# A change to a kernel

A Trainium2 kernel in Tile for eight cores. Each change is traced through the code before it is run; then its result is given, and at the end why.

## The inputs

From the reference program:

~~~python
kernel_name = 'mk_flamingo_gated_d1_seqx_r8_4635b0'
~~~

The reference program's inputs, by name, type and shape, before any split over the cores:

~~~text
x: bfloat16 [4, 256, 128]
ctx_1024: bfloat16 [4, 256, 128]
g_xattn: bfloat16 [1]
g_ffn: bfloat16 [1]
L0_xattn_igate_w: bfloat16 [8, 384]
L0_xattn_igate_b: bfloat16 [8]
L0_xattn_fgate_w: bfloat16 [8, 384]
L0_xattn_fgate_b: bfloat16 [8]
L0_xattn_ln_scale: bfloat16 [128]
L0_ffn_switch_w: bfloat16 [128, 8]
L0_ffn_switch_b: bfloat16 [8]
L0_ffn_w1: bfloat16 [8, 128, 512]
L0_ffn_b1: bfloat16 [8, 512]
L0_ffn_w2: bfloat16 [8, 512, 128]
L0_ffn_b2: bfloat16 [8, 128]
~~~

## The kernel

This version passes the check below.

~~~python
import numpy as np
import ml_dtypes
from concourse import bass, mybir
AF = mybir.ActivationFunctionType
ALU = mybir.AluOpType
AX = mybir.AxisListType
ET = mybir.EngineType
BF = mybir.dt.bfloat16
FH = mybir.dt.float16
F32 = mybir.dt.float32
P = 128
NH = 8
DH = 16
NEG = -1e30
OFF = -float(2.0 ** 99)
QS = 16.0
GRP = [list(range(8))]
def input_shard_spec():
    return {
        "x": (("core_a", "core_b"), None, None),
        "ctx_1024": (("core_a", "core_b"), None, None),
    }
def _const_a():
    i = np.arange(P)
    cols = [
        np.where(i[:, None] <= i[None, :], 0.0, NEG),
        np.repeat((i[:, None] // DH == np.arange(NH)[None, :]) * (0.25 / QS), DH + 1, axis=1),
        ((i[:, None] // DH) % 4 == np.arange(4)[None, :]) * (0.25 / QS),
        np.repeat(np.arange(8)[None, :], P, 0),
    ]
    return np.concatenate(cols, axis=1).astype(ml_dtypes.bfloat16)
def kernel(tc, ins, outs):
    nc = tc.nc
    out = outs[0]
    blob_a = nc.inline_tensor(_const_a(), name="blob_a")
    V, S, G, T = nc.vector, nc.scalar, nc.gpsimd, nc.tensor
    order = tc.manual_schedule(engines={ET.PE, ET.DVE, ET.Activation, ET.Pool, ET.SP})
    with tc.sbuf_pool(name="sb", bufs=1) as sb, tc.psum_pool(name="pa", bufs=1) as pa, order:
        def t(shape, dt, name):
            return sb.tile(shape, dt, name=name)
        X2 = t([P, 2, P], BF, "X2")
        C2 = t([P, 2, P], BF, "C2")
        Xo = t([P, P], BF, "Xo")
        Co = t([P, P], BF, "Co")
        FBr = t([P, 1], F32, "FBr")
        CA = t([P, blob_a.shape[1]], BF, "CA")
        W = t([16, 3, P], BF, "W")
        w1 = t([P, 8, 512], BF, "w1")
        w2 = t([P, 8, 4, P], BF, "w2")
        LNS = t([P, P], BF, "LNS")
        GG = t([P, 2], BF, "GG")
        sw = t([P, 8], BF, "sw")
        gbp = t([P, 16], BF, "gbp")
        swp = t([P, 8], BF, "swp")
        b1 = t([P, 512], BF, "b1")
        b2 = t([P, P], BF, "b2")
        ohT = t([P, P], BF, "ohT")
        ohp = t([P, P], BF, "ohp")
        Ib = t([P, P], BF, "Ib")
        Ih = t([P, P], FH, "Ih")
        Iq = t([P, P], FH, "Iq")
        If = t([P, P], F32, "If")
        Uf = t([P, P], F32, "Uf")
        Lf = t([P, P], F32, "Lf")
        zb = t([P, 512], BF, "zb")
        zl = t([P, P], BF, "zl")
        zf = t([P, P], F32, "zf")
        onf = t([P, P], F32, "onf")
        nof = t([P, P], F32, "nof")
        on = t([P, P], BF, "on")
        FBt = t([P, 2], F32, "FBt")
        gP = t([P, 8], F32, "gP")
        pI = t([40, 8], BF, "pI")
        nI = t([40, 8], BF, "nI")
        pH = t([40, P], BF, "pH")
        nH = t([40, P], BF, "nH")
        MT = CA[:, 0:128]
        BD = CA[:, 128:264]
        HM = CA[:, 264:268]
        iota = CA[:, 268:276]
        Ahl = t([40, P], BF, "Ahl")
        Mb = t([40, P], BF, "Mb")
        AEb = t([40, 1], BF, "AEb")
        dA = t([40, 8], BF, "dA")
        vO = t([P, 8, DH + 1], FH, "vO")
        vP1 = t([P, 8, DH + 1], BF, "vP1")
        vP = t([P, 8, DH + 1], FH, "vP")
        chalf = t([P, 2], F32, "chalf")
        S.preload_act_table(AF.Softplus)
        nc.sync.dma_start(out=X2[:], in_=ins["x"][0].rearrange("(j p) d -> p j d", p=P))
        G.dma_start(out=W[0:8], in_=ins["L0_xattn_igate_w"].rearrange("h (a d) -> h a d", a=3))
        nc.sync.dma_start(out=C2[:], in_=ins["ctx_1024"][0].rearrange("(j p) d -> p j d", p=P))
        nc.sync.dma_start(out=W[8:16], in_=ins["L0_xattn_fgate_w"].rearrange("h (a d) -> h a d", a=3))
        V.memset(zb[:], 0.0)
        V.memset(gbp[:], 0.0)
        V.memset(zf[:], 0.0)
        V.memset(onf[:], 1.0)
        V.memset(nof[:], -1.0)
        V.memset(on[:], 1.0)
        V.memset(chalf[:], -0.5)
        V.memset(b1[:], 0.0)
        V.memset(b2[:], 0.0)
        V.memset(ohp[:], 0.0)
        V.memset(ohp[:, 8:9], 1.0)
        V.memset(FBt[:, 0:1], OFF)
        V.memset(FBt[:, 1:2], 0.0)
        G.affine_select(out=Ib[:], in_=zb[:, 0:P], pattern=[[-1, P]], compare_op=ALU.not_equal, fill=1.0,
                        base=0, channel_multiplier=1)
        nc.sync.dma_start(out=gbp[0:1, 0:8], in_=ins["L0_xattn_igate_b"][:].unsqueeze(0))
        nc.sync.dma_start(out=gbp[0:1, 8:16], in_=ins["L0_xattn_fgate_b"][:].unsqueeze(0))
        nc.sync.dma_start(out=CA[:], in_=blob_a[:, :])
        G.affine_select(out=If[:], in_=zf[:], pattern=[[-1, P]], compare_op=ALU.not_equal, fill=1.0,
                        base=0, channel_multiplier=1)
        G.affine_select(out=Lf[:], in_=nof[:], pattern=[[-1, P]], compare_op=ALU.is_gt, fill=0.0,
                        base=0, channel_multiplier=1)
        G.affine_select(out=Uf[:], in_=onf[:], pattern=[[1, P]], compare_op=ALU.is_ge, fill=0.0,
                        base=0, channel_multiplier=-1)
        rG = G.snap(G.partition_id() % 2)
        G.tensor_copy(out=FBr[:], in_=FBt[:, bass.ds(rG, 1)])
        nc.sync.dma_start(out=GG[:, 0:1], in_=ins["g_xattn"][:].unsqueeze(0).to_broadcast([P, 1]))
        nc.sync.dma_start(out=GG[:, 1:2], in_=ins["g_ffn"][:].unsqueeze(0).to_broadcast([P, 1]))
        nc.sync.dma_start(out=LNS[:], in_=ins["L0_xattn_ln_scale"][:].unsqueeze(0).to_broadcast([P, P]))
        V.memset(swp[:], 0.0)
        V.memset(Mb[:], 0.0)
        V.memset(Ahl[:], 0.0)
        V.memset(pI[:], 0.0)
        V.memset(AEb[:], 0.0)
        V.memset(dA[:], 0.0)
        V.memset(vO[:, :, DH:DH + 1], 1.0)
        V.memset(vP1[:, :, DH:DH + 1], 1.0)
        nc.sync.dma_start(out=w1[:], in_=ins["L0_ffn_w1"].rearrange("e d f -> d e f"))
        nc.sync.dma_start(out=b2[0:8], in_=ins["L0_ffn_b2"][:, :])
        nc.sync.dma_start(out=b1[0:8], in_=ins["L0_ffn_b1"][:, :])
        nc.sync.dma_start(out=sw[:], in_=ins["L0_ffn_switch_w"][:, :])
        nc.sync.dma_start(out=swp[0:1], in_=ins["L0_ffn_switch_b"][:].unsqueeze(0))
        nc.sync.dma_start(out=w2[:], in_=ins["L0_ffn_w2"].rearrange("e (p c) d -> p e c d", c=4))
        trash = pa.tile([P, 512], F32, name="trash", tag="b7")
        def fill(n, w=512):
            for _ in range(n):
                T.matmul(trash[:, 0:w], zb[:, 0:P], zb[:, 0:w], start=True, stop=True)
        fill(4)
        fill(1, 128)
        st = t([P, 2, 6], F32, "st")
        mv = t([P, 2, 2], F32, "mv")
        rs = t([P, 2], F32, "rs")
        trx = pa.tile([P, 2, P], BF, name="trx", tag="b0")
        trc = pa.tile([P, 2, P], BF, name="trc", tag="b1")
        xT = t([P, 2, P], BF, "xT")
        cT = t([P, 2, P], BF, "cT")
        nm = t([16, 1], BF, "nm")
        junk = t([16, P], F32, "junk")
        wt = pa.tile([P, 2, 16], F32, name="wt", tag="b2")
        wT = t([P, 2, 16], BF, "wT")
        gq = pa.tile([P, 2, 16], F32, name="gq", tag="b3")
        gc = pa.tile([P, 2, 16], F32, name="gc", tag="b4")
        g = t([P, 2, 16], F32, "g")
        ve = t([P, 2], F32, "ve")
        Xs = [X2[:, 0], Xo[:]]
        Cs = [C2[:, 0], Co[:]]
        G.tensor_copy(out=Xo[:].unsqueeze(1), in_=X2[:, bass.ds(rG, 1), :])
        G.tensor_copy(out=Co[:].unsqueeze(1), in_=C2[:, bass.ds(rG, 1), :])
        with nc.allow_low_precision("the row mean only feeds a bf16 weight"):
            S.activation(junk[:], W[:, 0], AF.Identity, scale=-1.0 / P, accum_out=nm[:])
        T.transpose(trx[:, 0], Xs[0], Ib[:])
        fill(1, 256)
        T.transpose(trx[:, 1], Xs[1], Ib[:])
        T.transpose(trc[:, 0], Cs[0], Ib[:])
        fill(1, 128)
        T.transpose(trc[:, 1], Cs[1], Ib[:])
        T.matmul(wt[:, 1], W[:, 1], Ib[0:16, 0:16], start=True, stop=False)
        T.matmul(wt[:, 1], W[:, 2], Ib[0:16, 0:16], start=False, stop=True)
        T.matmul(wt[:, 0], W[:, 0], Ib[0:16, 0:16], start=True, stop=False)
        T.matmul(wt[:, 0], nm[:].to_broadcast([16, P]), Ib[0:16, 0:16], start=False, stop=True)
        fill(1, 384)
        for j in range(2):
            V.bn_stats(st[:, j], Xs[j])
            V.bn_aggr(mv[:, j], st[:, j])
        V.tensor_scalar(ve[:], mv[:, :, 1], 1e-5, None, op0=ALU.add)
        G.tensor_tensor(rs[:], ve[:], chalf[:], op=ALU.pow)
        S.copy(xT[:], trx[:])
        S.copy(wT[:], wt[:])
        V.tensor_copy(out=cT[:], in_=trc[:])
        for j in range(2):
            T.matmul(gc[:, j], on[:], gbp[:], start=True, stop=False)
            T.matmul(gc[:, j], cT[:, j], wT[:, 1], start=False, stop=True)
        for j in range(2):
            T.matmul(gq[:, j], xT[:, j], wT[:, 0], start=True, stop=True)
        V.tensor_scalar(Iq[:], Ib[:], QS, None, op0=ALU.mult)
        gqs = t([P, 2, 16], F32, "gqs")
        V.tensor_tensor(gqs[:], gq[:], rs[:].unsqueeze(2).to_broadcast([P, 2, 16]), op=ALU.mult)
        V.tensor_tensor(g[:], gqs[:], gc[:], op=ALU.add)
        sp = t([P, 2, 8], F32, "sp")
        S.activation(sp[:], g[:, :, 8:16], AF.Softplus, scale=-1.0)
        S.preload_act_table_set("natural_log_exp_and_others")
        V.tensor_scalar(gP[:], g[:, 0, 0:8], FBr[:], None, op0=ALU.add)
        xn = t([P, P], FH, "xn")
        V.tensor_scalar(xn[:], Xo[:], mv[:, 1, 0:1], rs[:, 1:2], op0=ALU.subtract, op1=ALU.mult)
        V.tensor_copy(out=pI[0:8], in_=Ib[0:8, 0:8])
        V.tensor_copy(out=pI[32:40], in_=Ib[32:40, 32:40])
        V.tensor_scalar(nI[:], Ib[0:40, 0:8], -1.0, None, op0=ALU.mult)
        V.tensor_copy(out=pH[:].rearrange("p (h d) -> p h d", h=8), in_=pI[:].unsqueeze(2).to_broadcast([40, 8, DH]))
        V.tensor_copy(out=Ih[:], in_=Ib[:])
        V.tensor_scalar(nH[:], pH[:], -1.0, None, op0=ALU.mult)
        kM = t([P, 4, P], FH, "kM")
        Xc = t([P, P], F32, "Xc")
        G.tensor_tensor(kM[:], cT[:, 1].unsqueeze(1).to_broadcast([P, 4, P]),
                        HM.unsqueeze(2).to_broadcast([P, 4, P]), op=ALU.mult)
        G.tensor_copy(out=vO[:, :, 0:DH], in_=Co[:].rearrange("p (h d) -> p h d", h=8))
        G.tensor_copy(out=vP1[:, :, 0:DH], in_=C2[:, 0].rearrange("p (h d) -> p h d", h=8))
        aP = pa.tile([8, P], F32, name="aP", tag="b2")
        aO = pa.tile([8, P], F32, name="aO", tag="b1")
        lds = [pa.tile([P, 4, P], F32, name=f"ld{hh}", tag=f"b{5 + hh}") for hh in range(2)]
        T.matmul(lds[0][:], Ib[:], MT.unsqueeze(1).to_broadcast([P, 4, P]), start=True, stop=False)
        fill(1, 256)
        T.matmul(aO[:], g[:, 1, 0:8], If[:], start=True, stop=False)
        T.matmul(aP[:], gP[:], If[:], start=True, stop=False)
        T.matmul(aP[:], sp[:, 0], Lf[:], start=False, stop=True)
        T.matmul(aO[:], sp[:, 1], Uf[:], start=False, stop=True)
        trq = pa.tile([P, P], F32, name="trq", tag="b0")
        T.matmul(trq[:], xn[:], Iq[:], start=True, stop=True)
        T.matmul(lds[1][:], Ib[:], MT.unsqueeze(1).to_broadcast([P, 4, P]), start=True, stop=False)
        qT = t([P, P], FH, "qT")
        AP_ = t([8, 1], F32, "AP_")
        V.reduce_max(out=AP_[:], in_=aP[:], axis=AX.X)
        V.tensor_copy(out=Ahl[0:8], in_=aO[:])
        V.tensor_tensor_scan(Mb[0:8], zf[0:8], aO[:], AP_[:], op0=ALU.add, op1=ALU.max)
        G.tensor_scalar(dA[0:8], nI[0:8], AP_[:], 0.0, op0=ALU.mult, op1=ALU.add)
        G.tensor_copy(out=AEb[0:8], in_=AP_[:])
        S.copy(qT[:], trq[:])
        V.tensor_tensor(Ahl[32:40], aO[:], Ahl[0:8], op=ALU.subtract)
        qkp = [pa.tile([P, 4, P], F32, name=f"qk{hh}", tag=f"b{3 + hh}") for hh in range(2)]
        ezp = pa.tile([P, 16], F32, name="ezp", tag="b7")
        wz = pa.tile([P, P], F32, name="wz", tag="b2")
        T.matmul(ezp[:, 0:8], Lf[:], sp[:, 0], start=True, stop=False)
        T.matmul(ezp[:, 0:8], If[:], gP[:], start=False, stop=False)
        T.matmul(ezp[:, 0:8], on[0:40, :], dA[:], start=False, stop=True)
        for m in range(4):
            for hh in range(2):
                ps = slice(64 * hh, 64 * hh + 64)
                T.matmul(qkp[hh][:, m], kM[ps, m], qT[ps, :], start=True, stop=True)
        for hh in range(2):
            for h in range(4):
                k = hh * 4 + h
                T.matmul(lds[hh][:, h], nI[:, k:k + 1].to_broadcast([40, P]), Mb[:], start=False, stop=False)
            T.matmul(lds[hh][:].rearrange("p h d -> p (h d)"), Ahl[:],
                     pI[:, hh * 4:hh * 4 + 4].unsqueeze(2).to_broadcast([40, 4, P]), start=False, stop=True)
        T.matmul(wz[:], nH[:], Mb[:], start=True, stop=False)
        T.matmul(wz[:], pH[:], AEb[:].to_broadcast([40, P]), start=False, stop=True)
        ew = t([P, 8], F32, "ew")
        ezn = t([P, 8], F32, "ezn")
        ez = t([P, P], F32, "ez")
        Eb = t([P, 8, P], FH, "Eb")
        Cb = t([P, 8, P], FH, "Cb")
        qks = t([P, 8, P], FH, "qks")
        em = t([P, 8], F32, "em")
        e2 = t([P, 2], F32, "e2")
        e3 = t([P, 2], F32, "e3")
        e4 = t([P, 2], F32, "e4")
        th = t([P, 2], F32, "th")
        gs = t([P, P], F32, "gs")
        stb = t([P, 136], FH, "stb")
        qTw = t([P, P], FH, "qTw")
        num = pa.tile([P, 8, DH + 1], F32, name="num", tag="b1")
        stp = pa.tile([P, 136], F32, name="stp", tag="b0")
        def expq(q):
            S.activation(Eb[:, 2 * q:2 * q + 2], lds[q // 2][:, (q % 2) * 2:(q % 2) * 2 + 2], AF.Exp)
        def mulq(q):
            hs = slice(2 * q, 2 * q + 2)
            V.tensor_tensor(Cb[:, hs], Eb[:, hs], qks[:, hs], op=ALU.mult)
        def pvq(q):
            for h in range(2 * q, 2 * q + 2):
                T.matmul(num[:, h], Cb[:, h], vO[:, h], start=(h == 0), stop=(h == 7))
        S.activation(e2[:], GG[:], AF.Exp, scale=2.0)
        G.tensor_scalar(e3[:], e2[:], 1.0, 0.0, op0=ALU.add, op1=ALU.add)
        S.activation(ew[:], ezp[:, 0:8], AF.Exp)
        S.copy(qks[:, 0:4], qkp[0][:])
        V.tensor_copy(out=qks[:, 4:8], in_=qkp[1][:])
        V.reciprocal(e4[:], e3[:])
        expq(0)
        G.tensor_tensor(vP[:], vP1[:], ew[:].unsqueeze(2).to_broadcast([P, 8, DH + 1]), op=ALU.mult)
        G.tensor_scalar(th[:], e4[:], -2.0, 1.0, op0=ALU.mult, op1=ALU.add)
        G.tensor_scalar(gs[:], LNS[:], th[:, 0:1], 0.0, op0=ALU.mult, op1=ALU.add)
        T.matmul(stp[:], C2[:, 0], vP[:].rearrange("p h d -> p (h d)"), start=True, stop=True)
        T.matmul(ezp[:, 8:16], Uf[:], sp[:, 1], start=True, stop=False)
        T.matmul(ezp[:, 8:16], Mb[:], nI[:], start=False, stop=True)
        mulq(0)
        pvq(0)
        expq(1)
        S.activation(ez[:], wz[:], AF.Exp)
        G.tensor_tensor(qTw[:], qT[:], ez[:], op=ALU.mult)
        V.tensor_tensor(stb[:], stp[:], BD, op=ALU.mult)
        mulq(1)
        pvq(1)
        expq(2)
        mulq(2)
        pvq(2)
        numf = num[:].rearrange("p h d -> p (h d)")
        T.matmul(numf[:, 0:102], qTw[:], stb[:, 0:102], start=False, stop=False)
        T.matmul(numf[:, 102:136], qTw[:], stb[:, 102:136], start=False, stop=False)
        expq(3)
        S.activation(ezn[:], ezp[:, 8:16], AF.Exp)
        G.tensor_scalar(em[:], ezn[:], 1e-6, 0.0, op0=ALU.add, op1=ALU.add)
        mulq(3)
        pvq(3)
        V.tensor_scalar(Xc[:], Xo[:], mv[:, 1, 0:1], None, op0=ALU.subtract)
        dx = t([P, 8], F32, "dx")
        dn = t([P, 8], F32, "dn")
        rn = t([P, 8], F32, "rn")
        hb = t([P, 8, DH], F32, "hb")
        hf = hb[:].rearrange("p h d -> p (h d)")
        den = num[:, :, DH]
        V.scalar_tensor_tensor(dx[:], den, 1e-6, em[:], op0=ALU.add, op1=ALU.max)
        V.scalar_tensor_tensor(dn[:], den, 1e-6, dx[:], op0=ALU.subtract, op1=ALU.max, reverse0=True)
        V.reciprocal(rn[:], dn[:])
        sh = t([P, 2], F32, "sh")
        V.scalar_tensor_tensor(hb[:], num[:, :, 0:DH], 1.0, rn[:].unsqueeze(2).to_broadcast([P, 8, DH]),
                               op0=ALU.mult, op1=ALU.mult, accum_out=sh[:, 0:1])
        def rstd(src, k, n):
            sq = t([P, P], F32, f"sq{n}")
            ss = t([P, 1], F32, f"ss{n}")
            s2 = t([P, 1], F32, f"s2{n}")
            lv = t([P, 1], F32, f"lv{n}")
            rr = t([P, 1], F32, f"rr{n}")
            S.activation(sq[:], src, AF.Square, scale=P ** -0.5, accum_out=ss[:])
            V.tensor_scalar(s2[:], sh[:, k:k + 1], sh[:, k:k + 1], -1e-5 * P * P, op0=ALU.mult, op1=ALU.add)
            S.activation(lv[:], s2[:], AF.Ln, scale=-1.0 / (P * P), bias=ss[:])
            S.activation(rr[:], lv[:], AF.Exp, scale=-0.5)
            return rr
        rr = rstd(hf, 0, "h")
        mh = t([P, 1], F32, "mh")
        hg = t([P, P], F32, "hg")
        x2c = t([P, P], F32, "x2c")
        x2 = t([P, P], F32, "x2")
        V.tensor_scalar(mh[:], sh[:, 0:1], 1.0 / P, None, op0=ALU.mult)
        V.scalar_tensor_tensor(hg[:], hf, mh[:], gs[:], op0=ALU.subtract, op1=ALU.mult)
        V.scalar_tensor_tensor(x2c[:], hg[:], rr[:], Xc[:], op0=ALU.mult, op1=ALU.add, accum_out=sh[:, 1:2])
        r3 = rstd(x2c[:], 1, "x")
        mx = t([P, 1], F32, "mx")
        tf = t([P, P], FH, "tf")
        Ir = t([P, P], FH, "Ir")
        S.preload_act_table(AF.Gelu_apprx_tanh)
        V.tensor_scalar(mx[:], sh[:, 1:2], 1.0 / P, None, op0=ALU.mult)
        V.memset(zl[:], 0.0)
        V.tensor_scalar(tf[:], x2c[:], mx[:], None, op0=ALU.subtract)
        V.tensor_scalar(x2[:], x2c[:], mv[:, 1, 0:1], None, op0=ALU.add)
        V.tensor_scalar(Ir[:], Ih[:], r3[:], None, op0=ALU.mult)
        hps = {}
        def bias1(e, cs=(0, 1, 2, 3)):
            if e not in hps:
                hps[e] = pa.tile([P, 4, P], F32, name=f"hp{e}", tag=f"b{(3, 4, 5, 6, 7, 0, 1, 2)[e]}")
            for c in cs:
                T.matmul(hps[e][:, c], b1[:, c::4], Ib[:, e:e + 1].to_broadcast([P, P]), start=(c == 0),
                         stop=False)
        def fillz(n, w=512):
            for _ in range(n):
                T.matmul(hps[5][:].rearrange("p c t -> p (c t)")[:, 0:w], zl[:], zb[:, 0:w],
                         start=False, stop=False)
        for e in (0, 1, 2, 3, 4, 6, 5):
            bias1(e)
        fillz(2)
        trt = pa.tile([P, P], F32, name="trt", tag="b2")
        T.matmul(trt[:], tf[:], Ir[:], start=True, stop=True)
        fillz(1, 384)
        tT = t([P, P], FH, "tT")
        V.tensor_copy(out=tT[:], in_=trt[:])
        lgt = pa.tile([P, 264], F32, name="lgt", tag="b2")
        lg = lgt[:, 256:264]
        mx8 = t([P, 8], F32, "mx8")
        ix8 = t([P, 8], mybir.dt.uint32, "ix8")
        oh = ohp[:, 0:8]
        dl = t([P, 8], F32, "dl")
        el = t([P, 8], F32, "el")
        se = t([P, 1], F32, "se")
        s1 = t([P, 1], F32, "s1")
        tnh = t([P, 8], F32, "tnh")
        dm = t([P, 8], F32, "dm")
        rd = t([P, 8], F32, "rd")
        cf = t([P, 9], F32, "cf")
        ob = t([P, P], BF, "ob")
        seen = t([P, 8], F32, "seen")
        ges = {}
        def w1_bank(e):
            for c in range(4):
                T.matmul(hps[e][:, c], w1[:, e, c::4], tT[:], start=False, stop=(c == 3))
        def gelu(e):
            ge = sb.tile([P, 4, P], BF, name=f"ge{e}", tag="ge", bufs=8)
            ges[e] = ge
            S.activation(ge[:], hps[e][:], AF.Gelu_apprx_tanh)
        def w2_bank(e):
            ys[e] = pa.tile([P, 1, P], F32, name=f"y{e}", tag=f"b{(3, 4, 5, 6, 7, 0, 1, 3)[e]}")
            for c in range(4):
                gt = g7[c // 2][:, c % 2] if e == 7 else ges[e][:, c]
                T.matmul(ys[e][:, 0], gt, w2[:, e, c], start=(c == 0), stop=(c == 3))
        def pick(e, prev):
            if e not in (2, 3, 4):
                V.tensor_copy(out=seen[:, e:e + 1], in_=ys[e][:, 0, 0:1])
            a = ob if e == 7 else t([P, P], F32, f"acc{e}")
            V.scalar_tensor_tensor(a[:], ys[e][:, 0], cf[:, e:e + 1], prev[:], op0=ALU.mult, op1=ALU.add)
            return a
        ys = {}
        T.matmul(lg, tT[:], sw[:], start=True, stop=False)
        T.matmul(lg, on[:], swp[:], start=False, stop=True)
        for e in range(4):
            w1_bank(e)
        ge = sb.tile([P, 4, P], BF, name="ge0", tag="ge", bufs=8)
        ges[0] = ge
        S.activation(ge[:, 0:2], hps[0][:, 0:2], AF.Gelu_apprx_tanh)
        V.max(out=mx8[:], in_=lg)
        V.tensor_scalar(dl[:], lg, mx8[:, 0:1], 0.5, op0=ALU.subtract, op1=ALU.mult)
        V.max_index(out=ix8[:], in_max=mx8[:], in_values=lg)
        S.activation(tnh[:], dl[:], AF.Tanh)
        S.activation(ge[:, 2:4], hps[0][:, 2:4], AF.Gelu_apprx_tanh)
        V.tensor_tensor(oh, iota, ix8[:, 0:1].to_broadcast([P, 8]), op=ALU.is_equal)
        V.tensor_scalar(dm[:], tnh[:], -1.0, 1.0, op0=ALU.mult, op1=ALU.add)
        V.reciprocal(rd[:], dm[:])
        V.tensor_scalar(el[:], rd[:], 2.0, -8.0, op0=ALU.mult, op1=ALU.add, accum_out=se[:])
        for e in range(1, 4):
            gelu(e)
        T.matmul(lgt[:, 0:128], ohp[:], Ib[:], start=True, stop=True)
        V.tensor_copy(out=ohT[:], in_=lgt[:, 0:128])
        V.reciprocal(s1[:], se[:])
        V.tensor_scalar(cf[:], ohp[:, 0:9], s1[:], th[:, 1:2], op0=ALU.mult, op1=ALU.mult)
        w1_bank(4)
        gelu(4)
        w2_bank(0)
        w1_bank(5)
        gelu(5)
        T.matmul(lgt[:, 128:256], ohT[:], b2[:], start=True, stop=True)
        pa0 = pick(0, x2)
        accb = t([P, P], F32, "accb")
        V.tensor_scalar(accb[:], lgt[:, 128:256], cf[:, 8:9], None, op0=ALU.mult)
        w2_bank(1)
        pb = pick(1, accb)
        w2_bank(2)
        pa0 = pick(2, pa0)
        w1_bank(6)
        gelu(6)
        w2_bank(3)
        pb = pick(3, pb)
        bias1(7, (0, 1))
        w2_bank(4)
        bias1(7, (2, 3))
        pa0 = pick(4, pa0)
        accs = t([P, P], F32, "accs")
        V.tensor_tensor(accs[:], pa0[:], pb[:], op=ALU.add)
        w1_bank(7)
        g7 = [t([P, 2, P], BF, f"g7{i}") for i in range(2)]
        for i in range(2):
            S.activation(g7[i][:], hps[7][:, 2 * i:2 * i + 2], AF.Gelu_apprx_tanh)
        for e in range(5, 8):
            w2_bank(e)
            accs = pick(e, accs)
        every = t([P, 8, P], BF, "every")
        with tc.collective(replica_groups=GRP, shared_outs=[every[:]], sems=1) as cc:
            (recv,) = cc.sems
            cc.remote_dma_broadcast_einops(every[:], ob[:], remote_sem=recv, repeat="R (q j) f -> S (R q) j f",
                                            sizes={"q": 16, "j": 8})
            cc.wait_inc(recv, 16, acquire=[every[:]])
        nc.sync.dma_start(out=out[:, :, :].flatten().rearrange("(p f) -> p f", p=P), in_=every[:].rearrange("p j f -> p (j f)"))
~~~

## The check

Each version is built for the chip and then run in the instruction-level simulator with its race detector on. The run must end, and the outputs must be finite and agree with the reference within bounds. A version can fail by a data race, a semaphore race, a deadlock, NaN or inf, wrong values, a read of memory that it has not written, or a refusal by the build. The simulator fills memory that was never written with NaN and refuses most reads of bytes that still belong to an earlier tile. Tile gives a tile its slot at its first write; tiles of one tag take their slots in the order in which the code first writes them, while other ready work may be reordered; a deadlock over slots is found when the kernel is built. The race detector takes semaphore waits and drains, with what follows from them, as order. Queue order serves between TensorE's matmuls and transposes, except in the row-tile case below; on another engine it does not order a compute instruction's write after an earlier compute instruction's read, whatever the distance. It also counts as data races, when nothing orders them, two engines on one PSUM bank and 32-partition quadrant, reads included; two matmuls from different row tiles of one tiling mode into one bank and quadrant; and two Pool instructions in which different Q7 cores both read or both write the same 16 partitions, the cores being counted from each operand's start partition. A wait on an engine's compute instruction covers its earlier compute instructions. Most reads of SBUF or PSUM bytes last written under another tensor's name are refused, padding included.

## Change 1, to the kernel above

~~~diff
--- before.py
+++ after.py
@@ -13,7 +13,7 @@
 DH = 16
 NEG = -1e30
 OFF = -float(2.0 ** 99)
-QS = 16.0
+QS = 8.0
 GRP = [list(range(8))]
 def input_shard_spec():
     return {
@@ -27,6 +27,7 @@
         np.repeat((i[:, None] // DH == np.arange(NH)[None, :]) * (0.25 / QS), DH + 1, axis=1),
         ((i[:, None] // DH) % 4 == np.arange(4)[None, :]) * (0.25 / QS),
         np.repeat(np.arange(8)[None, :], P, 0),
+        (i[:, None] == i[None, :]) - 1.0 / P,
     ]
     return np.concatenate(cols, axis=1).astype(ml_dtypes.bfloat16)
 def kernel(tc, ins, outs):
@@ -42,7 +43,6 @@
         C2 = t([P, 2, P], BF, "C2")
         Xo = t([P, P], BF, "Xo")
         Co = t([P, P], BF, "Co")
-        FBr = t([P, 1], F32, "FBr")
         CA = t([P, blob_a.shape[1]], BF, "CA")
         W = t([16, 3, P], BF, "W")
         w1 = t([P, 8, 512], BF, "w1")
@@ -50,7 +50,7 @@
         LNS = t([P, P], BF, "LNS")
         GG = t([P, 2], BF, "GG")
         sw = t([P, 8], BF, "sw")
-        gbp = t([P, 16], BF, "gbp")
+        gbp = t([P, 2, 16], BF, "gbp")
         swp = t([P, 8], BF, "swp")
         b1 = t([P, 512], BF, "b1")
         b2 = t([P, P], BF, "b2")
@@ -58,7 +58,6 @@
         ohp = t([P, P], BF, "ohp")
         Ib = t([P, P], BF, "Ib")
         Ih = t([P, P], FH, "Ih")
-        Iq = t([P, P], FH, "Iq")
         If = t([P, P], F32, "If")
         Uf = t([P, P], F32, "Uf")
         Lf = t([P, P], F32, "Lf")
@@ -69,7 +68,7 @@
         nof = t([P, P], F32, "nof")
         on = t([P, P], BF, "on")
         FBt = t([P, 2], F32, "FBt")
-        gP = t([P, 8], F32, "gP")
+        g = t([P, 2, 32], F32, "g")
         pI = t([40, 8], BF, "pI")
         nI = t([40, 8], BF, "nI")
         pH = t([40, P], BF, "pH")
@@ -78,6 +77,7 @@
         BD = CA[:, 128:264]
         HM = CA[:, 264:268]
         iota = CA[:, 268:276]
+        CM = CA[:, 276:404]
         Ahl = t([40, P], BF, "Ahl")
         Mb = t([40, P], BF, "Mb")
         AEb = t([40, 1], BF, "AEb")
@@ -102,13 +102,16 @@
         V.memset(b2[:], 0.0)
         V.memset(ohp[:], 0.0)
         V.memset(ohp[:, 8:9], 1.0)
+        V.memset(g[:], 0.0)
         V.memset(FBt[:, 0:1], OFF)
         V.memset(FBt[:, 1:2], 0.0)
         G.affine_select(out=Ib[:], in_=zb[:, 0:P], pattern=[[-1, P]], compare_op=ALU.not_equal, fill=1.0,
                         base=0, channel_multiplier=1)
-        nc.sync.dma_start(out=gbp[0:1, 0:8], in_=ins["L0_xattn_igate_b"][:].unsqueeze(0))
-        nc.sync.dma_start(out=gbp[0:1, 8:16], in_=ins["L0_xattn_fgate_b"][:].unsqueeze(0))
         nc.sync.dma_start(out=CA[:], in_=blob_a[:, :])
+        nc.sync.dma_start(out=gbp[0:1, :, 0:8],
+                          in_=ins["L0_xattn_igate_b"][:].unsqueeze(0).unsqueeze(0).to_broadcast([1, 2, 8]))
+        nc.sync.dma_start(out=gbp[0:1, :, 8:16],
+                          in_=ins["L0_xattn_fgate_b"][:].unsqueeze(0).unsqueeze(0).to_broadcast([1, 2, 8]))
         G.affine_select(out=If[:], in_=zf[:], pattern=[[-1, P]], compare_op=ALU.not_equal, fill=1.0,
                         base=0, channel_multiplier=1)
         G.affine_select(out=Lf[:], in_=nof[:], pattern=[[-1, P]], compare_op=ALU.is_gt, fill=0.0,
@@ -116,7 +119,7 @@
         G.affine_select(out=Uf[:], in_=onf[:], pattern=[[1, P]], compare_op=ALU.is_ge, fill=0.0,
                         base=0, channel_multiplier=-1)
         rG = G.snap(G.partition_id() % 2)
-        G.tensor_copy(out=FBr[:], in_=FBt[:, bass.ds(rG, 1)])
+        G.tensor_copy(out=gbp[32:33, 1, 0:8], in_=FBt[32:33, bass.ds(rG, 1)].to_broadcast([1, 8]))
         nc.sync.dma_start(out=GG[:, 0:1], in_=ins["g_xattn"][:].unsqueeze(0).to_broadcast([P, 1]))
         nc.sync.dma_start(out=GG[:, 1:2], in_=ins["g_ffn"][:].unsqueeze(0).to_broadcast([P, 1]))
         nc.sync.dma_start(out=LNS[:], in_=ins["L0_xattn_ln_scale"][:].unsqueeze(0).to_broadcast([P, P]))
@@ -148,13 +151,18 @@
         xT = t([P, 2, P], BF, "xT")
         cT = t([P, 2, P], BF, "cT")
         nm = t([16, 1], BF, "nm")
+        qT = t([P, P], FH, "qT")
+        kM = t([P, 4, P], FH, "kM")
         junk = t([16, P], F32, "junk")
         wt = pa.tile([P, 2, 16], F32, name="wt", tag="b2")
         wT = t([P, 2, 16], BF, "wT")
         gq = pa.tile([P, 2, 16], F32, name="gq", tag="b3")
         gc = pa.tile([P, 2, 16], F32, name="gc", tag="b4")
-        g = t([P, 2, 16], F32, "g")
         ve = t([P, 2], F32, "ve")
+        sd = t([P, 2], F32, "sd")
+        lds = [pa.tile([P, 4, P], F32, name=f"ld{hh}", tag=f"b{5 + hh}") for hh in range(2)]
+        def masks(hh, h):
+            T.matmul(lds[hh][:, h:h + 2], Ib[:], MT.unsqueeze(1).to_broadcast([P, 2, P]), start=(h == 0), stop=False)
         Xs = [X2[:, 0], Xo[:]]
         Cs = [C2[:, 0], Co[:]]
         G.tensor_copy(out=Xo[:].unsqueeze(1), in_=X2[:, bass.ds(rG, 1), :])
@@ -171,73 +179,71 @@
         T.matmul(wt[:, 1], W[:, 2], Ib[0:16, 0:16], start=False, stop=True)
         T.matmul(wt[:, 0], W[:, 0], Ib[0:16, 0:16], start=True, stop=False)
         T.matmul(wt[:, 0], nm[:].to_broadcast([16, P]), Ib[0:16, 0:16], start=False, stop=True)
-        fill(1, 384)
         for j in range(2):
-            V.bn_stats(st[:, j], Xs[j])
-            V.bn_aggr(mv[:, j], st[:, j])
+            V.bn_stats(st[:, 1 - j], Xs[j])
+            V.bn_aggr(mv[:, 1 - j], st[:, 1 - j])
         V.tensor_scalar(ve[:], mv[:, :, 1], 1e-5, None, op0=ALU.add)
         G.tensor_tensor(rs[:], ve[:], chalf[:], op=ALU.pow)
         S.copy(xT[:], trx[:])
+        trq = pa.tile([P, P], F32, name="trq", tag="b0")
+        T.matmul(trq[:], CM, xT[:, 1], start=True, stop=True)
+        masks(0, 0)
         S.copy(wT[:], wt[:])
         V.tensor_copy(out=cT[:], in_=trc[:])
         for j in range(2):
-            T.matmul(gc[:, j], on[:], gbp[:], start=True, stop=False)
-            T.matmul(gc[:, j], cT[:, j], wT[:, 1], start=False, stop=True)
+            T.matmul(gc[:, 1 - j], cT[:, j], wT[:, 1], start=(j == 0), stop=False)
         for j in range(2):
-            T.matmul(gq[:, j], xT[:, j], wT[:, 0], start=True, stop=True)
-        V.tensor_scalar(Iq[:], Ib[:], QS, None, op0=ALU.mult)
+            T.matmul(gq[:, 1 - j], xT[:, j], wT[:, 0], start=True, stop=True)
+        T.matmul(gc[:].rearrange("p a b -> p (a b)"), on[:], gbp[:].rearrange("p a b -> p (a b)"), start=False,
+                 stop=True)
+        masks(0, 2)
+        masks(1, 0)
+        masks(1, 2)
+        S.copy(qT[:], trq[:])
+        V.tensor_tensor(kM[:], cT[:, 1].unsqueeze(1).to_broadcast([P, 4, P]),
+                        HM.unsqueeze(2).to_broadcast([P, 4, P]), op=ALU.mult)
         gqs = t([P, 2, 16], F32, "gqs")
         V.tensor_tensor(gqs[:], gq[:], rs[:].unsqueeze(2).to_broadcast([P, 2, 16]), op=ALU.mult)
-        V.tensor_tensor(g[:], gqs[:], gc[:], op=ALU.add)
+        V.tensor_tensor(g[:, :, 0:16], gqs[:], gc[:], op=ALU.add)
         sp = t([P, 2, 8], F32, "sp")
         S.activation(sp[:], g[:, :, 8:16], AF.Softplus, scale=-1.0)
         S.preload_act_table_set("natural_log_exp_and_others")
-        V.tensor_scalar(gP[:], g[:, 0, 0:8], FBr[:], None, op0=ALU.add)
-        xn = t([P, P], FH, "xn")
-        V.tensor_scalar(xn[:], Xo[:], mv[:, 1, 0:1], rs[:, 1:2], op0=ALU.subtract, op1=ALU.mult)
         V.tensor_copy(out=pI[0:8], in_=Ib[0:8, 0:8])
         V.tensor_copy(out=pI[32:40], in_=Ib[32:40, 32:40])
         V.tensor_scalar(nI[:], Ib[0:40, 0:8], -1.0, None, op0=ALU.mult)
         V.tensor_copy(out=pH[:].rearrange("p (h d) -> p h d", h=8), in_=pI[:].unsqueeze(2).to_broadcast([40, 8, DH]))
         V.tensor_copy(out=Ih[:], in_=Ib[:])
+        V.tensor_scalar(sd[:, 0:1], ve[:, 0:1], rs[:, 0:1], 1.0 / QS, op0=ALU.mult, op1=ALU.mult)
         V.tensor_scalar(nH[:], pH[:], -1.0, None, op0=ALU.mult)
-        kM = t([P, 4, P], FH, "kM")
+        V.tensor_scalar(sd[:, 1:2], sd[:, 0:1], 1e-6, None, op0=ALU.mult)
         Xc = t([P, P], F32, "Xc")
-        G.tensor_tensor(kM[:], cT[:, 1].unsqueeze(1).to_broadcast([P, 4, P]),
-                        HM.unsqueeze(2).to_broadcast([P, 4, P]), op=ALU.mult)
         G.tensor_copy(out=vO[:, :, 0:DH], in_=Co[:].rearrange("p (h d) -> p h d", h=8))
         G.tensor_copy(out=vP1[:, :, 0:DH], in_=C2[:, 0].rearrange("p (h d) -> p h d", h=8))
-        aP = pa.tile([8, P], F32, name="aP", tag="b2")
-        aO = pa.tile([8, P], F32, name="aO", tag="b1")
-        lds = [pa.tile([P, 4, P], F32, name=f"ld{hh}", tag=f"b{5 + hh}") for hh in range(2)]
-        T.matmul(lds[0][:], Ib[:], MT.unsqueeze(1).to_broadcast([P, 4, P]), start=True, stop=False)
-        fill(1, 256)
-        T.matmul(aO[:], g[:, 1, 0:8], If[:], start=True, stop=False)
-        T.matmul(aP[:], gP[:], If[:], start=True, stop=False)
-        T.matmul(aP[:], sp[:, 0], Lf[:], start=False, stop=True)
-        T.matmul(aO[:], sp[:, 1], Uf[:], start=False, stop=True)
-        trq = pa.tile([P, P], F32, name="trq", tag="b0")
-        T.matmul(trq[:], xn[:], Iq[:], start=True, stop=True)
-        T.matmul(lds[1][:], Ib[:], MT.unsqueeze(1).to_broadcast([P, 4, P]), start=True, stop=False)
-        qT = t([P, P], FH, "qT")
+        aa = pa.tile([40, P], F32, name="aa", tag="b1")
+        aO = aa[0:8]
+        aP = aa[32:40]
+        gf = g[:].rearrange("p a b -> p (a b)")
+        gP = gf[:, 32:40]
+        T.matmul(aa[:], gf[:, 0:40], If[:], start=True, stop=False)
+        T.matmul(aP, sp[:, 1], Lf[:], start=False, stop=True)
+        T.matmul(aO, sp[:, 0], Uf[:], start=False, stop=True)
         AP_ = t([8, 1], F32, "AP_")
-        V.reduce_max(out=AP_[:], in_=aP[:], axis=AX.X)
-        V.tensor_copy(out=Ahl[0:8], in_=aO[:])
-        V.tensor_tensor_scan(Mb[0:8], zf[0:8], aO[:], AP_[:], op0=ALU.add, op1=ALU.max)
+        V.reduce_max(out=AP_[:], in_=aP, axis=AX.X)
+        V.tensor_copy(out=Ahl[0:8], in_=aO)
+        V.tensor_tensor_scan(Mb[0:8], zf[0:8], aO, AP_[:], op0=ALU.add, op1=ALU.max)
         G.tensor_scalar(dA[0:8], nI[0:8], AP_[:], 0.0, op0=ALU.mult, op1=ALU.add)
         G.tensor_copy(out=AEb[0:8], in_=AP_[:])
-        S.copy(qT[:], trq[:])
-        V.tensor_tensor(Ahl[32:40], aO[:], Ahl[0:8], op=ALU.subtract)
+        V.tensor_tensor(Ahl[32:40], aO, Ahl[0:8], op=ALU.subtract)
         qkp = [pa.tile([P, 4, P], F32, name=f"qk{hh}", tag=f"b{3 + hh}") for hh in range(2)]
         ezp = pa.tile([P, 16], F32, name="ezp", tag="b7")
         wz = pa.tile([P, P], F32, name="wz", tag="b2")
-        T.matmul(ezp[:, 0:8], Lf[:], sp[:, 0], start=True, stop=False)
-        T.matmul(ezp[:, 0:8], If[:], gP[:], start=False, stop=False)
-        T.matmul(ezp[:, 0:8], on[0:40, :], dA[:], start=False, stop=True)
         for m in range(4):
             for hh in range(2):
                 ps = slice(64 * hh, 64 * hh + 64)
                 T.matmul(qkp[hh][:, m], kM[ps, m], qT[ps, :], start=True, stop=True)
+        T.matmul(ezp[:, 0:8], Lf[:], sp[:, 1], start=True, stop=False)
+        T.matmul(ezp[:, 0:8], If[:], gP, start=False, stop=False)
+        T.matmul(ezp[:, 0:8], on[0:40, :], dA[:], start=False, stop=True)
         for hh in range(2):
             for h in range(4):
                 k = hh * 4 + h
@@ -272,16 +278,16 @@
                 T.matmul(num[:, h], Cb[:, h], vO[:, h], start=(h == 0), stop=(h == 7))
         S.activation(e2[:], GG[:], AF.Exp, scale=2.0)
         G.tensor_scalar(e3[:], e2[:], 1.0, 0.0, op0=ALU.add, op1=ALU.add)
+        S.copy(qks[:, 0:4], qkp[0][:])
         S.activation(ew[:], ezp[:, 0:8], AF.Exp)
-        S.copy(qks[:, 0:4], qkp[0][:])
+        V.reciprocal(e4[:], e3[:])
         V.tensor_copy(out=qks[:, 4:8], in_=qkp[1][:])
-        V.reciprocal(e4[:], e3[:])
         expq(0)
         G.tensor_tensor(vP[:], vP1[:], ew[:].unsqueeze(2).to_broadcast([P, 8, DH + 1]), op=ALU.mult)
         G.tensor_scalar(th[:], e4[:], -2.0, 1.0, op0=ALU.mult, op1=ALU.add)
         G.tensor_scalar(gs[:], LNS[:], th[:, 0:1], 0.0, op0=ALU.mult, op1=ALU.add)
         T.matmul(stp[:], C2[:, 0], vP[:].rearrange("p h d -> p (h d)"), start=True, stop=True)
-        T.matmul(ezp[:, 8:16], Uf[:], sp[:, 1], start=True, stop=False)
+        T.matmul(ezp[:, 8:16], Uf[:], sp[:, 0], start=True, stop=False)
         T.matmul(ezp[:, 8:16], Mb[:], nI[:], start=False, stop=True)
         mulq(0)
         pvq(0)
@@ -299,18 +305,18 @@
         T.matmul(numf[:, 102:136], qTw[:], stb[:, 102:136], start=False, stop=False)
         expq(3)
         S.activation(ezn[:], ezp[:, 8:16], AF.Exp)
-        G.tensor_scalar(em[:], ezn[:], 1e-6, 0.0, op0=ALU.add, op1=ALU.add)
+        G.tensor_scalar(em[:], ezn[:], 1e-6, sd[:, 0:1], op0=ALU.add, op1=ALU.mult)
         mulq(3)
         pvq(3)
-        V.tensor_scalar(Xc[:], Xo[:], mv[:, 1, 0:1], None, op0=ALU.subtract)
+        V.tensor_scalar(Xc[:], Xo[:], mv[:, 0, 0:1], None, op0=ALU.subtract)
         dx = t([P, 8], F32, "dx")
         dn = t([P, 8], F32, "dn")
         rn = t([P, 8], F32, "rn")
         hb = t([P, 8, DH], F32, "hb")
         hf = hb[:].rearrange("p h d -> p (h d)")
         den = num[:, :, DH]
-        V.scalar_tensor_tensor(dx[:], den, 1e-6, em[:], op0=ALU.add, op1=ALU.max)
-        V.scalar_tensor_tensor(dn[:], den, 1e-6, dx[:], op0=ALU.subtract, op1=ALU.max, reverse0=True)
+        V.scalar_tensor_tensor(dx[:], den, sd[:, 1:2], em[:], op0=ALU.add, op1=ALU.max)
+        V.scalar_tensor_tensor(dn[:], den, sd[:, 1:2], dx[:], op0=ALU.subtract, op1=ALU.max, reverse0=True)
         V.reciprocal(rn[:], dn[:])
         sh = t([P, 2], F32, "sh")
         V.scalar_tensor_tensor(hb[:], num[:, :, 0:DH], 1.0, rn[:].unsqueeze(2).to_broadcast([P, 8, DH]),
@@ -342,7 +348,7 @@
         V.tensor_scalar(mx[:], sh[:, 1:2], 1.0 / P, None, op0=ALU.mult)
         V.memset(zl[:], 0.0)
         V.tensor_scalar(tf[:], x2c[:], mx[:], None, op0=ALU.subtract)
-        V.tensor_scalar(x2[:], x2c[:], mv[:, 1, 0:1], None, op0=ALU.add)
+        V.tensor_scalar(x2[:], x2c[:], mv[:, 0, 0:1], None, op0=ALU.add)
         V.tensor_scalar(Ir[:], Ih[:], r3[:], None, op0=ALU.mult)
         hps = {}
         def bias1(e, cs=(0, 1, 2, 3)):
~~~

### Trace

1. The diff, hunk by hunk.
- `QS` goes 16 to 8; `_const_a` gains `I - 1/P`, so `CA` is 404 columns and `CM = CA[:, 276:404]`.
- `FBr`, `Iq`, `gP`, `xn` go. `gbp` becomes [P,2,16] and `g` [P,2,32], zeroed.
- Two gate-bias DMAs are broadcast to both chunks; a Pool copy writes `gbp[32:33, 1, 0:8]`.
- `lds` (b5, b6) masks move up in four pieces; `trq` (b0) becomes `CM` times `xT[:, 1]`; `kM` moves from Pool to DVE.
- Chunk indices of `st`, `mv`, `gc`, `gq`, `g`, `sp` swap: own is 0, previous is 1.
- `aP` and `aO` become one tile `aa` [40,P] in b1.
- `sd` is new and scales `em` and the 1e-6 constants.
- Two fills go; `qks` and `ew` are reordered, and the `ezp` matmuls move after `qkp`.

2. Does the missing normalisation of q still give right values? `CM` is symmetric, so `trq[m,n]` is the centred own token n. 1 - 1/128 = 127/128 and -1/128 are exact in bf16. Formerly q was 16·xn with masks 0.25/16; now it is xn/rs with masks 0.25/8, so numerator and denominator grow by (1/rs)/8. `sd[:, 0:1]` is `ve * rs / 8` = sqrt(ve)/8, the same factor. `em` is (ezn+1e-6)·sd, and `sd[:, 1:2]` is 1e-6·sd, so `dn` is the old one times sd. `BD` carries the same 0.25/8 into `stb`. The factor cancels in `hb`.

3. Are the swapped indices consistent? `V.bn_aggr(mv[:, 1 - j], ...)` puts `Xs[1]`, which is own, at 0. `Xc` and `x2` read `mv[:, 0, 0:1]`, and `sd` reads index 0. `ezp[:, 0:8]` takes `sp[:, 1]` (previous), and `ezp[:, 8:16]` takes `sp[:, 0]`. All readers of the old indices are changed.

4. Accumulation in `gc`: j=0 writes `gc[:, 1]` with `start=True` and clears the bank's bits; j=1 writes `gc[:, 0]` with start False onto clear bits and overwrites; the 32-column bias matmul then adds on set bits. This is the Trainium skill's PSUM idiom of one `first_mm` per bank. `masks(0, 0)` starts columns 0-1 and `masks(0, 2)` overwrites 2-3; bank b6 is the same. The offset -2^99 is exact in bf16 and absorbs its neighbours, so `g[:, 1, 0:8]` is exactly OFF when rG=0, and `ezp` still cancels OFF with `dA` to 0.

5. `aa`: `gf[:, 0:40]` has own i gates at 0-7, own f gates at 8-15, zeros at 16-31 and previous i gates at 32-39. The zeros come from `V.memset(g[:], 0.0)`, so no unwritten byte is read. M=40 sets bits on two quadrants. Then `aP` adds at partitions 32-39 and `aO` at 0-7, both with K=128, hence one row tile. The DVE reads `aP` in quadrant 1 and the `aO` matmul writes quadrant 0: different quadrants, no collision. A reduction from PSUM start 32 into SBUF start 0 is not a two-SBUF-input case.

6. Slots. b0: `trx`, `trq`, `stp`; `trq` needs the read by `S.copy(xT[:], trx[:])`, which sits earlier on ACT. b1: `trc`, `aa`, `num`. b2: `wt`, `wz`. b7: `trash`, `ezp`. PE reaches `trq` after the `wt` matmuls, and ACT waits for `trx` first, so no cycle shows. `kM` on DVE waits only for `cT` and `CA`. Masks need `CA`, whose DMA waits for nothing on PE.

7. New operands. `em` mixes an immediate and a pointer scalar on Pool in SBUF; the `dx` pointer is SBUF beside PSUM `den`. The bias DMA repeats its source only; the destination `gbp[0:1, :, 0:8]` names each element once. `gbp` is zeroed first, so the ones-matmul over 128 partitions reads written bytes.

8. The Pool copy `G.tensor_copy(out=gbp[32:33, 1, 0:8], in_=FBt[32:33, ...])` starts at partition 32. Every other Pool compute instruction here starts at 0, among them the `affine_select` calls, `Xo`, `Co`, `dA`, `AEb`, `vO`. Could the Q7 rule apply? Cores are counted from the operand's start partition, so core 0 reads and writes partitions 32-47 here. In the neighbouring `G.affine_select(out=Uf[:], in_=onf[:], ...)`, core 2 reads and writes partitions 32-47. Two different cores therefore write, and read, the same 16 partitions; the check counts that as a race, and its wording asks for no common bytes.

9. Is there an order between the two? The copy's data dependences are on `gbp` and `FBt`, both last written by DVE memsets, and on the register `rG`. None is a Pool result in SBUF. `Uf` depends on the DVE memset of `onf`. No DVE instruction ahead of those memsets waits for Pool, so no path leads from the end of `Uf` to the copy. The Trainium skill's GPSIMD page states that consecutive Pool instructions are no barrier between Q7 cores: core 0 may go on while core 2 is still in `Uf`.

10. The other neighbour: `G.tensor_copy(out=Xo[:].unsqueeze(1), in_=X2[:, bass.ds(rG, 1), :])` follows, with core 2 writing partitions 32-47. It waits for the `X2` DMA, which depends on no Pool copy, so that pair is unordered too. The old `FBr` copy covered 128 partitions from 0, with core k on its own slice, and could not meet this rule. Whether the builder adds a wait for this hazard is not in the printed lines; dependences through tile bytes do not ask for one.

11. Weighing. The algebra, accumulation bits, slots and new operands hold. The one open place is the Pool copy at start partition 32 beside Pool instructions at start 0, with no semaphore between them. The pair occurs on every schedule, since the queue order is written out. The forecast is a data race, reported between the `gbp` copy and a neighbour such as `Uf` or `Xo`; a pass would require waits inserted by the builder.

Verdict before the run: it fails with a data race (chance of passing: 39 in 100).

### Result

The version passed the check.

## Why change 1 passed

A near version deadlocked:

~~~text
concourse.bass_interp.DeadlockException: Deadlock detected!
Tile trq_205 (needed by I-233, InstMatmult from kernel.py::183) is waiting for a slot of tag 'b0' of pool 'pa' (bufs=1); all of that tag's slots are held by trx_203.
If the tiles on a line above must be live at the same time, raise bufs= for their tag or give some of them another tag.
Core 0, ins I-234, InstMatmult from kernel.py::166 deadlocked waiting for instruction I-233, InstMatmult from kernel.py::183 to start in instruction I-234
Core 0, ins I-241, InstTensorCopy from kernel.py::190 deadlocked waiting for instruction I-233, InstMatmult from kernel.py::183 to complete in instruction I-241
[cut]
~~~

From that version to this one:

~~~diff
--- before.py
+++ after.py
@@ -149,5 +149,4 @@
         trx = pa.tile([P, 2, P], BF, name="trx", tag="b0")
         trc = pa.tile([P, 2, P], BF, name="trc", tag="b1")
-        trq = pa.tile([P, P], F32, name="trq", tag="b0")
         xT = t([P, 2, P], BF, "xT")
         cT = t([P, 2, P], BF, "cT")
@@ -164,5 +163,5 @@
         lds = [pa.tile([P, 4, P], F32, name=f"ld{hh}", tag=f"b{5 + hh}") for hh in range(2)]
         def masks(hh, h):
-            T.matmul(lds[hh][:, h:h + 2], Ib[:], MT.unsqueeze(1).to_broadcast([P, 2, P]), start=True, stop=False)
+            T.matmul(lds[hh][:, h:h + 2], Ib[:], MT.unsqueeze(1).to_broadcast([P, 2, P]), start=(h == 0), stop=False)
         Xs = [X2[:, 0], Xo[:]]
         Cs = [C2[:, 0], Co[:]]
@@ -181,6 +180,4 @@
         T.matmul(wt[:, 0], W[:, 0], Ib[0:16, 0:16], start=True, stop=False)
         T.matmul(wt[:, 0], nm[:].to_broadcast([16, P]), Ib[0:16, 0:16], start=False, stop=True)
-        T.matmul(trq[:], CM, xT[:, 1], start=True, stop=True)
-        masks(0, 0)
         for j in range(2):
             V.bn_stats(st[:, 1 - j], Xs[j])
@@ -189,8 +186,11 @@
         G.tensor_tensor(rs[:], ve[:], chalf[:], op=ALU.pow)
         S.copy(xT[:], trx[:])
+        trq = pa.tile([P, P], F32, name="trq", tag="b0")
+        T.matmul(trq[:], CM, xT[:, 1], start=True, stop=True)
+        masks(0, 0)
         S.copy(wT[:], wt[:])
         V.tensor_copy(out=cT[:], in_=trc[:])
         for j in range(2):
-            T.matmul(gc[:, 1 - j], cT[:, j], wT[:, 1], start=True, stop=False)
+            T.matmul(gc[:, 1 - j], cT[:, j], wT[:, 1], start=(j == 0), stop=False)
         for j in range(2):
             T.matmul(gq[:, 1 - j], xT[:, j], wT[:, 0], start=True, stop=True)
~~~

The change could most easily have broken at `trq`, which shares tag b0 and its one slot with `trx`. Here `S.copy(xT[:], trx[:])` is written before `T.matmul(trq[:], CM, xT[:, 1], start=True, stop=True)`. The matmul then waits for a copy that can run: the copy fills `xT` and is the last reader of `trx`, so the slot frees.

The near version had the matmul first. Its message says I-233 waits for the b0 slot held by `trx`, while I-241, by the hunk's line count that very copy, waits for I-233 to complete. The copy overwrites `xT`, which the earlier-written matmul reads, so each waits for the other. The `masks` matmul I-234 is merely behind I-233. The rule is the message's slot line together with program-order dependences. Tile found this while building, so nothing reached a chip.

The near version also had `start=True` in every `masks` call and in both `gc` matmuls of the `j` loop. By the PSUM skill page the second would clear the bank's bits, so later matmuls would overwrite the columns written first (not run). `start=(h == 0)` and `start=(j == 0)` prevent that here.

The trace in hindsight. Step 8 named the Q7 hazard correctly; steps 9 to 11 went wrong. Step 9 took the data dependences as the only source of waits and concluded that no path led from `Uf` to the `gbp` copy. Step 10 called the `Xo` pair unordered on the same ground, though it left open whether the builder adds a wait, and step 11 then forecast a data race. That Tile adds nothing between Pool instructions with different start partitions was never checked. Tile places the waits between instructions here, so the missing byte dependence alone did not show an unordered program. The hazard is real on trn2. The pass shows only that no race was reported; what ordered the pair, if anything did, is not printed.

Step 9's statement that consecutive Pool instructions are no barrier between Q7 cores is true of the chip, but it does not say which waits Tile adds.

Step 6 had the real risk right, though without the write-after-read half of the cycle. Step 4 closed the start flags correctly.

To carry over. When a matmul into a one-slot PSUM tag is moved, check that the copy which releases the previous tile, and fills the matmul's operand, is written before it. For a Pool operand at a new start partition under Tile, a missing byte dependence alone does not make a race certain.
